# A change to a kernel

A Trainium2 kernel in Tile for eight cores. Each change is traced through the code before it is run; then its result is given, and at the end why.

## The inputs

From the reference program:

~~~python
kernel_name = 'mk_seq_postln_d1_jaxref_r8_ef3ef9'
_drawn_inputs = setup_float32
def setup_float32(seed: int=0):
    np.random.seed(seed)
    _w = jnp.asarray
    def _L0_attn_setup():
        import jax, jax.numpy as jnp
        import numpy as np
        HIDDEN = 512
        NHQ = 32
        NHKV = 8
        HEAD_DIM = HIDDEN // NHQ
        THETA = 10000.0
        def _rope(x, theta_base):
            b, h, s, d = x.shape
            inv_freq = 1.0 / theta_base ** (jnp.arange(0, d, 2, dtype=jnp.float32)[:d // 2] / d)
            freqs = jnp.arange(s, dtype=jnp.float32)[:, None] * inv_freq[None, :]
            cos = jnp.cos(freqs).astype(x.dtype)
            sin = jnp.sin(freqs).astype(x.dtype)
            x1, x2 = (x[..., :d // 2], x[..., d // 2:])
            return jnp.concatenate([x1 * cos - x2 * sin, x2 * cos + x1 * sin], axis=-1)
        key = jax.random.key(0)
        ks = jax.random.split(key, 5)
        std = 1.0 / np.sqrt(HIDDEN)
        x = jax.random.normal(ks[0], (2, 256, HIDDEN), dtype=jnp.float32)
        Wq = jax.random.normal(ks[1], (HIDDEN, HIDDEN), dtype=jnp.float32) * std
        Wk = jax.random.normal(ks[2], (HIDDEN, NHKV * HEAD_DIM), dtype=jnp.float32) * std
        Wv = jax.random.normal(ks[3], (HIDDEN, NHKV * HEAD_DIM), dtype=jnp.float32) * std
        Wo = jax.random.normal(ks[4], (HIDDEN, HIDDEN), dtype=jnp.float32) * std
        return {'x': x, 'Wq': Wq, 'Wk': Wk, 'Wv': Wv, 'Wo': Wo}
    _L0_attn_in = _L0_attn_setup()
    def _L0_ffn_setup():
        import jax, jax.numpy as jnp
        import numpy as np
        TOP_K = 2
        key = jax.random.key(0)
        k0, k1, k2 = jax.random.split(key, 3)
        B, S, D, H, E = (4, 256, 512, 512, 8)
        sc = 1.0 / np.sqrt(D).astype(np.float32)
        x = jax.random.normal(k0, (B, S, D), dtype=jnp.float32)
        W_gate = jax.random.normal(k1, (D, E), dtype=jnp.float32) * sc
        b_gate = jnp.zeros((E,), dtype=jnp.float32)
        W_e = jax.random.normal(k2, (E, D, H), dtype=jnp.float32) * sc
        b_e = jnp.zeros((E, H), dtype=jnp.float32)
        return {'x': x, 'W_gate': W_gate, 'b_gate': b_gate, 'W_e': W_e, 'b_e': b_e}
    _L0_ffn_in = _L0_ffn_setup()
    _d = {'L0_attn_x': _L0_attn_in['x'], 'L0_attn_Wq': _L0_attn_in['Wq'], 'L0_attn_Wk': _L0_attn_in['Wk'], 'L0_attn_Wv': _L0_attn_in['Wv'], 'L0_attn_Wo': _L0_attn_in['Wo'], 'L0_ffn_W_gate': _L0_ffn_in['W_gate'], 'L0_ffn_b_gate': _L0_ffn_in['b_gate'], 'L0_ffn_W_e': _L0_ffn_in['W_e'], 'L0_ffn_b_e': _L0_ffn_in['b_e']}
    _x0 = _d['L0_attn_x']
    _d['L0_attn_x'] = jax.random.normal(jax.random.fold_in(jax.random.key(0), 1), (2, 1024, 512), dtype=_x0.dtype)
    del _x0
    return _d
def setup_float32(seed=0):
    import zlib
    import numpy as np
    out = dict(_drawn_inputs(seed))
    spreads = {'L0_ffn_b_gate': (0.0, 0.1), 'L0_ffn_b_e': (0.0, 0.1)}
    factors = {}
    for name, (base, spread) in spreads.items():
        noise = np.random.default_rng([zlib.crc32(name.encode()), seed]).standard_normal(out[name].shape)
        drawn = base * np.exp(spread * noise) if base else spread * noise
        out[name] = jnp.asarray(drawn.astype(out[name].dtype))
    for name, factor in factors.items():
        out[name] = (out[name] * factor).astype(out[name].dtype)
    return out
def setup_inputs():
    return {k: jnp.asarray(v).astype(jnp.bfloat16) for k, v in setup_float32(0).items()}
~~~

## The kernel

This version passes the check below.

~~~python
from contextlib import ExitStack
import ml_dtypes
import numpy as np
import concourse.bass as bass
from concourse import mybir
from concourse.libnrt import PhysicalAddress, get_dma_mask_from_physical, logical_to_physical_core_id
BF = mybir.dt.bfloat16
F32 = mybir.dt.float32
F16 = mybir.dt.float16
ALU = mybir.AluOpType
ACTF = mybir.ActivationFunctionType
ENG = mybir.EngineType
AX = mybir.AxisListType
S, D, NH, NKV, HD, E = 1024, 512, 32, 8, 16, 8
P = 128
def input_shard_spec():
    return {"L0_attn_x": ("core_a", None, None)}
def _tables():
    inv = 1.0 / 10000.0 ** (np.arange(0, HD, 2, dtype=np.float32) / HD)
    fr = np.arange(S, dtype=np.float32)[:, None] * inv[None, :]
    cos, sin = np.cos(fr), np.sin(fr)
    cosf = np.concatenate([cos, cos], 1)
    sinf = np.concatenate([-sin, sin], 1)
    g = 32 * np.arange(4)[:, None, None] + np.arange(32)[None, None, :]
    tok = 4 * (128 * np.arange(2)[:, None, None, None] + g[None]) + np.arange(4)[None, None, :, None]
    kt = np.zeros((P, 2, 4, 4, 32), np.float32)
    for j in range(4):
        kt[32 * j:32 * j + 16] = np.moveaxis(cosf[tok], -1, 0)
        kt[32 * j + 16:32 * j + 32] = np.moveaxis(sinf[tok], -1, 0)
    qt = np.zeros((4, P, 2, 32), np.float32)
    for i in range(4):
        t = 4 * (128 * np.arange(2)[None, :] + np.arange(128)[:, None]) + i
        qt[i, :, :, :16] = cosf[t]
        qt[i, :, :, 16:] = sinf[t]
    mk = np.zeros((4, P, 32), np.float32)
    for i in range(4):
        for r in range(4):
            for g in range(32):
                mk[i, 32 * r + g] = (4 * g + r <= 4 * np.arange(32) + i)
    return kt.reshape(P, 1024), qt.reshape(4, P, 64), mk
def kernel(tc, ins, outs):
    nc = tc.nc
    x, out = ins["L0_attn_x"], outs[0]
    Wq, Wk, Wv, Wo = (ins["L0_attn_" + n] for n in ("Wq", "Wk", "Wv", "Wo"))
    Wg, bg, We, be = (ins["L0_ffn_" + n] for n in ("W_gate", "b_gate", "W_e", "b_e"))
    kt_np, qt_np, mk_np = _tables()
    bfnp = ml_dtypes.bfloat16
    ktab_d = nc.inline_tensor(kt_np.astype(np.float16), name="ktab")
    qtab_d = nc.inline_tensor(qt_np.astype(np.float32), name="qtab")
    mask_d = nc.inline_tensor(mk_np.astype(bfnp), name="cmask")
    id_np = np.concatenate([np.eye(P), np.tile(np.eye(64), (2, 1))], 1).astype(np.float32)
    id_d = nc.inline_tensor(id_np.astype(bfnp), name="ident")
    nbe_d = nc.dram_tensor("nbe_dram", [E, D], BF)
    pid = nc.partition_id()
    ii = pid & 3
    with ExitStack() as st:
        cst = st.enter_context(tc.sbuf_pool(name="cst", bufs=1))
        wk2 = st.enter_context(tc.sbuf_pool(name="wk2", bufs=2))
        ppool = st.enter_context(tc.sbuf_pool(name="pp", bufs=6))
        psS = st.enter_context(tc.psum_pool(name="psS", bufs=2))
        psO = st.enter_context(tc.psum_pool(name="psO", bufs=1))
        psM = st.enter_context(tc.psum_pool(name="psM", bufs=3))
        idf = cst.tile([P, P + 64], BF, name="ident_sb")
        ident = idf[:, 0:P]
        fold = idf[:, P:P + 64]
        x_sb = [cst.tile([P, 4, D], BF, name=f"x_sb{t}") for t in range(2)]
        Wk_sb = cst.tile([P, 4, 128], BF, name="Wk_sb")
        Wv_sb = cst.tile([P, 4, 128], BF, name="Wv_sb")
        Wq_sb = cst.tile([P, 4, D], BF, name="Wq_sb")
        ktab = cst.tile([P, 2, 512], F16, name="ktab_sb")
        qtab = cst.tile([P, 2, 32], F32, name="qtab_sb")
        mask = cst.tile([P, 32], BF, name="mask_sb")
        xod = cst.tile([P, 4, D], BF, name="xod")
        ones = cst.tile([P, P], BF, name="ones")
        Wo_sb = cst.tile([P, 4, D], BF, name="Wo_sb")
        Wg_sb = cst.tile([P, 4, E], BF, name="Wg_sb")
        We_sb = cst.tile([P, E, 4, D], BF, name="We_sb")
        bgb = cst.tile([P, E], BF, name="bgb")
        bE = cst.tile([E, D], BF, name="bE")
        nbE = cst.tile([E, D], BF, name="nbE")
        nb2 = cst.tile([P, 4, D], BF, name="nb2")
        warm = cst.tile([P, 512], BF, name="warm")
        scr = cst.tile([P, 1], F32, name="scr")
        mhalf = cst.tile([P, 1], F32, name="mhalf")
        half = cst.tile([P, 1], F32, name="half")
        nc.vector.memset(warm[:], 0.0)
        nc.vector.memset(mhalf[:], -0.5)
        xv = x.rearrange("o (t p r) d -> (o t) p (r d)", t=2, p=P, r=4)
        nc.sync.dma_start(out=x_sb[0][:].rearrange("p r d -> p (r d)"), in_=xv[0])
        nc.scalar.dma_start(out=idf[:], in_=id_d[:, :])
        nc.scalar.dma_start(out=Wk_sb[:], in_=Wk.rearrange("(p k) n -> p k n", p=P))
        nc.sync.dma_start(out=Wq_sb[:], in_=Wq.rearrange("(p k) n -> p k n", p=P))
        nc.scalar.dma_start(out=ktab[:].rearrange("p t n -> p (t n)"), in_=ktab_d[:, :])
        nc.scalar.dma_start(out=Wv_sb[:], in_=Wv.rearrange("(p k) n -> p k n", p=P))
        nc.sync.dma_start(out=qtab[:].rearrange("p t n -> p (t n)"), in_=qtab_d[bass.ds(ii, 1), :, :].rearrange("o p n -> (o p) n"))
        nc.sync.dma_start(out=mask[:], in_=mask_d[bass.ds(ii, 1), :, :].rearrange("o p n -> (o p) n"))
        nc.sync.dma_start(out=x_sb[1][:].rearrange("p r d -> p (r d)"), in_=xv[1])
        nc.sync.dma_start(out=Wo_sb[:], in_=Wo.rearrange("(p k) n -> p k n", p=P))
        xov = x.rearrange("o (s p r) d -> p (o s) r d", s=4, p=64, r=4)
        xon = xov[:, :, bass.ds(ii, 1), :].rearrange("p s r d -> p s (r d)")
        nc.sync.dma_start(out=xod[64:128], in_=xon)
        nc.sync.dma_start(out=xod[0:64], in_=xon)
        nc.sync.dma_start(out=Wg_sb[:], in_=Wg.rearrange("(p k) n -> p k n", p=P))
        nc.sync.dma_start(out=bE[:], in_=be[:, :])
        nc.sync.dma_start(out=bgb[:], in_=bg.rearrange("(o e) -> o e", o=1).to_broadcast([P, E]))
        for e in range(E):
            nc.sync.dma_start(out=We_sb[:, e], in_=We[e].rearrange("(p k) n -> p k n", p=P))
        def warmup(n):
            wps = psM.tile([P, 512], F32, name="wps", tag="m")
            for i in range(n):
                nc.tensor.matmul(wps[:], lhsT=warm[:, 0:P], rhs=warm[:], start=True, stop=True)
        Vaug = cst.tile([P, 8, 8, 32], BF, name="Vaug")
        WkE = cst.tile([P, 4, 8, 2, HD], BF, name="WkE")
        xT = [cst.tile([P, 4, 4, P], BF, name=f"xT{t}") for t in range(2)]
        KT = [cst.tile([P, 2, 4, P], BF, name=f"KT{t}") for t in range(2)]
        QT = [cst.tile([P, 2, 4, P], BF, name=f"QT{t}") for t in range(2)]
        WoC = cst.tile([P, 4, D], BF, name="WoC")
        mxd = cst.tile([P, 4, 64], BF, name="mxd")
        O_tok = [cst.tile([64, D], BF, name=f"O_tok{s}") for s in range(4)]
        wmean = cst.tile([P, 4], F32, name="wmean")
        xmean = cst.tile([P, 4, 2], F32, name="xmean")
        xhl = cst.tile([P, 4], F32, name="xhl")
        junk = cst.tile([P, D], BF, name="junk")
        land = [cst.tile([64, 8, n, D], BF, name=f"land{i}") for i, n in enumerate((3, 1))]
        groups = [list(range(8))]
        cc = st.enter_context(tc.collective(replica_groups=groups, shared_outs=[land[0][:], land[1][:]], sems=2))
        def x_tr(t, r, act):
            o = xT[t][:].rearrange("p k b (r g) -> p r k b g", r=4)
            ps = psM.tile([P, 4, P], BF, name="xps", tag="m")
            for k in range(4):
                nc.tensor.transpose(ps[:, k, :], x_sb[t][:, r, k::4], ident)
            eng = nc.scalar.copy if act else nc.vector.tensor_copy
            eng(out=o[:, r], in_=ps[:].rearrange("p k (b g) -> p k b g", b=4))
        qps, qab, qds = {}, {}, {}
        xqs_ = {}
        def xq_copy(t):
            xq = xqs_[t] = wk2.tile([P, 4, P], BF, name="xq")
            xqs = xT[t][:].rearrange("p k b (r g) -> p (k b) r g", r=4)[:, :, bass.ds(ii, 1), :]
            nc.vector.tensor_copy(out=xq[:].rearrange("p k (b g) -> p (k b) g", b=4), in_=xqs.rearrange("p c r g -> p c (r g)"))
        def q_proj(t):
            xq = xqs_[t]
            qps[t] = psM.tile([P, D], F32, name="qp", tag="m")
            for k in range(4):
                nc.tensor.matmul(qps[t][:], lhsT=xq[:, k], rhs=Wq_sb[:, k], start=k == 0, stop=k == 3)
        def q_rope(t, f):
            qa = wk2.tile([P, 16, HD], F32, name="qa")
            qb = wk2.tile([P, 16, HD], F32, name="qb")
            qd = qds[t, f] = wk2.tile([P, 4, 4, 2, HD], BF, name="qd")
            qpv = qps[t][:].rearrange("p (f h d) -> p f h d", f=2, h=16)[:, f]
            cosb = qtab[:, t, 0:16].unsqueeze(1).to_broadcast([P, 16, HD])
            s0 = qtab[:, t, 16:24].unsqueeze(1).to_broadcast([P, 16, 8])
            s1 = qtab[:, t, 24:32].unsqueeze(1).to_broadcast([P, 16, 8])
            nc.vector.tensor_tensor(out=qa[:], in0=qpv, in1=cosb, op=ALU.mult)
            nc.vector.tensor_tensor(out=qb[:, :, 0:8], in0=qpv[:, :, 8:16], in1=s0, op=ALU.mult)
            nc.vector.tensor_tensor(out=qb[:, :, 8:16], in0=qpv[:, :, 0:8], in1=s1, op=ALU.mult)
            nc.vector.tensor_tensor(out=qd[:, :, :, 0, :].rearrange("p q j d -> p j q d"),
                                    in0=qa[:].rearrange("p (j q) d -> p j q d", j=4),
                                    in1=qb[:].rearrange("p (j q) d -> p j q d", j=4), op=ALU.add)
            qdf = qd[:].rearrange("p q j c d -> p (q j) c d")
            nc.vector.tensor_copy(out=qdf[:, :, 1, :], in_=qdf[:, :, 0, :])
        def q_tr(t, f, act):
            qtp = psM.tile([P, 4, P], BF, name="qtp", tag="m")
            qdv = qds[t, f][:].rearrange("p q j c d -> p q (j c d)")
            for q in range(4):
                nc.tensor.transpose(qtp[:, q], qdv[:, q], ident)
            (nc.scalar.copy if act else nc.vector.tensor_copy)(out=QT[t][:, f], in_=qtp[:])
        def k_proj(t, hf):
            kp = psM.tile([P, 512], F32, name="kp", tag="m")
            for k in range(4):
                nc.tensor.matmul(kp[:], lhsT=WkE[:, k, 4 * hf:4 * hf + 4].rearrange("p g c d -> p (g c d)"),
                                 rhs=xT[t][:, k].rearrange("p r q -> p (r q)"), start=k == 0, stop=k == 3)
            nc.vector.tensor_tensor(out=KT[t][:, hf].rearrange("p r q -> p (r q)"), in0=kp[:], in1=ktab[:, t], op=ALU.mult)
        def v_proj(t):
            vp = psM.tile([P, 4, 128], F32, name="vp", tag="m")
            for jb in range(4):
                for k in range(4):
                    nc.tensor.matmul(vp[:, jb], lhsT=xT[t][:, k, jb], rhs=Wv_sb[:, k], start=k == 0, stop=k == 3)
            nc.vector.tensor_copy(out=Vaug[:, 4 * t:4 * t + 4, :, 0:16].rearrange("p j g d -> p (j g) d"),
                                  in_=vp[:].rearrange("p j (g d) -> p (j g) d", g=8))
        def wo_mean(k):
            nc.scalar.activation(out=junk[:], in_=Wo_sb[:, k], func=ACTF.Copy, scale=1.0 / D, accum_out=wmean[:, k:k + 1])
        def wo_center(k):
            nc.vector.tensor_scalar(out=WoC[:, k], in0=Wo_sb[:, k], scalar1=wmean[:, k:k + 1], scalar2=None, op0=ALU.subtract)
        def x_mean(s):
            bs = wk2.tile([P, 6], F32, name="xbs")
            nc.vector.bn_stats(out=bs[:], in_=xod[:, s])
            nc.vector.bn_aggr(out=xmean[:, s], in_=bs[:])
        def x_mean_split():
            hi = wk2.tile([P, 4], BF, name="xhi")
            nc.vector.tensor_scalar(out=hi[:], in0=xmean[:, :, 0], scalar1=-1.0, scalar2=None, op0=ALU.mult)
            nc.vector.tensor_copy(out=xhl[0:64], in_=hi[0:64])
            nc.vector.scalar_tensor_tensor(out=xhl[64:128], in0=xmean[64:128, :, 0], scalar=-1.0, in1=hi[64:128],
                                           op0=ALU.mult, op1=ALU.subtract)
            nc.gpsimd.tensor_tensor(out=mxd[:], in0=fold.unsqueeze(1).to_broadcast([P, 4, 64]),
                                    in1=xhl[:].unsqueeze(2).to_broadcast([P, 4, 64]), op=ALU.mult)
        pts, OTt = {}, {}
        def scores(g, on_dve=False):
            s, hf, pr = g
            t, h = divmod(s, 2)
            q0 = 64 * h
            dgl = pr == s
            nB = 32 if dgl else 64
            w = 64 + nB
            sps = []
            for jp in range(2):
                sp = psS.tile([P, 2, 512], F32, name="sp", tag="s")
                spv = sp[:, :, 0:4 * w].rearrange("p u (q n) -> p u q n", q=4)
                sps.append(spv)
                for b in range(2):
                    j = 2 * pr + b
                    tk, jb = divmod(j, 4)
                    o0, n = (0, 64) if b == 0 else (64, nB)
                    for u in range(2):
                        jj = 2 * jp + u
                        nc.tensor.matmul(spv[:, u, :, o0:o0 + n], lhsT=KT[tk][32 * jj:32 * jj + 32, hf, jb],
                                         rhs=QT[t][32 * jj:32 * jj + 32, hf, :, q0 + 64 - n:q0 + 64], start=True, stop=True)
            pts[g] = []
            for jp in range(2):
                pt = ppool.tile([P, 2, 4, 128], BF, name="pt")
                nc.scalar.activation(out=pt[:, :, :, 0:w], in_=sps[jp], func=ACTF.Exp, scale=0.25)
                if dgl:
                    pm = pt[:, :, :, 0:128].rearrange("p u q (b n) -> p (u q) b n", b=2)[:, :, :, 0:32]
                    (nc.vector if on_dve or jp == 1 else nc.gpsimd).tensor_tensor(out=pm, in0=pm, in1=mask[:].unsqueeze(1).unsqueeze(1).to_broadcast([P, 8, 2, 32]), op=ALU.mult)
                pts[g].append(pt)
        def pv(g):
            s, hf, pr = g
            nB = 32 if pr == s else 64
            if hf == 0 and pr == 0:
                OTt[s] = psO.tile([P, 2, 4, 64], F32, name="OTs")
            OT = OTt[s][:, hf]
            for b in range(2):
                j = 2 * pr + b
                o0, n = (0, 64) if b == 0 else (64, nB)
                for jj in range(4):
                    nc.tensor.matmul(OT[32 * jj:32 * jj + 32, :, 64 - n:64], lhsT=Vaug[:, j, 4 * hf + jj, :],
                                     rhs=pts[g][jj // 2][:, jj % 2, :, o0:o0 + n], start=j == 0, stop=j == 2 * s + 1)
        def o_fin(s, hf, act):
            ots = wk2.tile([P, 4, 64], BF, name="ots")
            (nc.scalar.copy if act else nc.vector.tensor_copy)(out=ots[:], in_=OTt[s][:, hf])
            def rest():
                otp = psM.tile([64, 4, 4, 32], BF, name="otp", tag="m")
                for q in range(4):
                    nc.tensor.transpose(otp[:, q].rearrange("p j c -> p (j c)"), ots[:, q], ident)
                rcp = wk2.tile([64, 4, 4, 1], F32, name="rcp")
                nc.vector.reciprocal(out=rcp[:], in_=otp[:, :, :, 16:17])
                ov = O_tok[s][:].rearrange("p (f j q d) -> p f q j d", f=2, j=4, q=4)
                nc.vector.tensor_tensor(out=ov[:, hf], in0=otp[:, :, :, 0:16], in1=rcp[:].to_broadcast([64, 4, 4, 16]), op=ALU.mult)
            return rest
        def ffn(s):
            y2 = land[s // 3][:, 0, s % 3]
            tail = s == 3
            v = {}
            def a():
                o2 = psM.tile([P, 4, 64], BF, name="o2", tag="m")
                for k in range(4):
                    nc.tensor.transpose(o2[:, k], O_tok[s][:, k::4], ident[0:64, 0:64])
                v["OTn"] = wk2.tile([P, 4, 64], BF, name="OTn")
                nc.vector.tensor_copy(out=v["OTn"][:], in_=o2[:])
            def b():
                sT = v["sT"] = psM.tile([P, 5, 64], F32, name="sT", tag="m")
                nc.tensor.matmul(sT[:, 0:4], lhsT=ones[:], rhs=mxd[:, s].unsqueeze(1).to_broadcast([P, 4, 64]), start=True, stop=False)
                for k in range(4):
                    nc.tensor.matmul(sT[:, k], lhsT=xod[0:64, s, k::4], rhs=ident[0:64, 0:64], start=False, stop=False)
                for k in range(4):
                    for c in range(4):
                        nc.tensor.matmul(sT[:, k], lhsT=WoC[:, c, k::4], rhs=v["OTn"][:, c], start=False, stop=k == 3 and c == 3)
                xh = v["xh"] = wk2.tile([P, 2, 4, 64], BF, name="xh")
                nc.vector.tensor_copy(out=xh[:, 0], in_=sT[:, 0:4])
                v["sq"] = wk2.tile([P, 4, 64], BF, name="sq")
                nc.scalar.activation(out=v["sq"][:], in_=sT[:, 0:4], func=ACTF.Square)
                nc.vector.tensor_tensor(out=xh[:, 1], in0=sT[:, 0:4], in1=xh[:, 0], op=ALU.subtract)
            def gate():
                lp = v["lp"] = psM.tile([P, E], F32, name="lp", tag="m")
                for k in range(4):
                    for h in range(2):
                        nc.tensor.matmul(v["sT"][64 * h:64 * h + 64, 4, 0:1], lhsT=v["sq"][:, k], rhs=ones[:, 0:1], start=k == 0, stop=k == 3)
                ve = v["ve"] = wk2.tile([P, 1], F32, name="ve")
                nc.vector.tensor_scalar(out=ve[:], in0=v["sT"][:, 4, 0:1], scalar1=1.0 / D, scalar2=1e-5, op0=ALU.mult, op1=ALU.add)
                sd = v["sd"] = wk2.tile([P, 1], F32, name="sd")
                nc.gpsimd.tensor_tensor(out=sd[:], in0=ve[:], in1=half[:], op=ALU.pow)
                for a_ in range(2):
                    for k in range(4):
                        for h in range(2):
                            nc.tensor.matmul(lp[64 * h:64 * h + 64, 0:E], lhsT=v["xh"][:, a_, k], rhs=Wg_sb[:, k],
                                             start=a_ == 0 and k == 0, stop=a_ == 1 and k == 3)
            def top2():
                lg = wk2.tile([P, E], F32, name="lg")
                nc.vector.scalar_tensor_tensor(out=lg[:], in0=bgb[:], scalar=v["sd"][:], in1=v["lp"][:, 0:E], op0=ALU.mult, op1=ALU.add)
                m8 = wk2.tile([P, 8], F32, name="m8")
                nc.vector.max(out=m8[:], in_=lg[:])
                nc.vector.memset(m8[:, 2:8], 3.0e38)
                lr = wk2.tile([P, E], F32, name="lr")
                nc.vector.match_replace(out=lr[:], in_to_replace=m8[:], in_values=lg[:], imm_value=-3.0e38)
                w = wk2.tile([P, E], F32, name="w")
                nc.vector.tensor_tensor(out=w[:], in0=lg[:], in1=lr[:], op=ALU.not_equal)
                v["wb"] = wk2.tile([64, E], BF, name="wb")
                nc.vector.tensor_scalar(out=v["wb"][:], in0=w[0:64], scalar1=v["sd"][0:64], scalar2=0.5, op0=ALU.mult, op1=ALU.mult)
                dg = v["dg"] = wk2.tile([P, 4, 64], BF, name="dg")
                for h in range(2):
                    hs = slice(64 * h, 64 * h + 64)
                    nc.gpsimd.tensor_tensor(out=dg[hs], in0=hfold[hs].unsqueeze(1).to_broadcast([64, 4, 64]),
                                            in1=w[hs, h::2].unsqueeze(2).to_broadcast([64, 4, 64]), op=ALU.mult)
            def z(p):
                zp = psM.tile([P, D], F32, name="zp", tag="m")
                for k in range(4):
                    for h in range(2):
                        nc.tensor.matmul(zp[64 * h:64 * h + 64], lhsT=v["xh"][:, 0, k], rhs=We_sb[:, 2 * p + h, k], start=k == 0, stop=k == 3)
                v["z", p] = zp
            def r(p):
                v["r", p] = ppool.tile([P, D], BF, name="r")
                nc.vector.scalar_tensor_tensor(out=v["r", p][:], in0=nb2[:, p], scalar=v["sd"][:], in1=v["z", p][:], op0=ALU.mult, op1=ALU.max)
            def y(p):
                nc.tensor.matmul(v["yp"][:], lhsT=v["dg"][:, p], rhs=v["r", p][:], start=False, stop=p == 3)
            def wbias():
                wtp = psM.tile([E, 64], BF, name="wtp", tag="m")
                nc.tensor.transpose(wtp[:], v["wb"][:], ident[0:64, 0:64])
                wT = v["wT"] = wk2.tile([E, 64], BF, name="wT")
                nc.vector.tensor_copy(out=wT[:], in_=wtp[:])
            def y0():
                yp = v["yp"] = psM.tile([64, D], F32, name="yp", tag="m")
                nc.tensor.matmul(yp[:], lhsT=v["wT"][:], rhs=bE[:], start=True, stop=False)
                for a_ in range(2):
                    for k in range(4):
                        nc.tensor.matmul(yp[:, k::4], lhsT=v["xh"][:, a_, k], rhs=ident, start=False, stop=False)
            def fin():
                y(3)
                yp = v["yp"]
                bs = wk2.tile([64, 6], F32, name="bs")
                mv = wk2.tile([64, 2], F32, name="mv")
                v2 = wk2.tile([64, 1], F32, name="v2")
                rs = wk2.tile([64, 1], F32, name="rs")
                nc.vector.bn_stats(out=bs[:], in_=yp[:])
                nc.vector.bn_aggr(out=mv[:], in_=bs[:])
                nc.vector.scalar_tensor_tensor(out=v2[:], in0=v["ve"][0:64], scalar=1e-5, in1=mv[:, 1:2], op0=ALU.mult, op1=ALU.add)
                nc.gpsimd.tensor_tensor(out=rs[:], in0=v2[:], in1=mhalf[0:64], op=ALU.pow)
                if tail:
                    nc.vector.tensor_scalar(out=y2, in0=yp[:], scalar1=mv[:, 0:1], scalar2=rs[:], op0=ALU.subtract, op1=ALU.mult)
                else:
                    nm = wk2.tile([64, 1], F32, name="nm")
                    nc.vector.scalar_tensor_tensor(out=nm[:], in0=mv[:, 0:1], scalar=-1.0, in1=rs[:], op0=ALU.mult, op1=ALU.mult)
                    v["nm"], v["rs"] = nm, rs
            def fin2():
                nc.scalar.activation(out=y2, in_=v["yp"][:], func=ACTF.Identity, bias=v["nm"][:], scale=v["rs"][:])
            L = lambda f, *a_: (lambda: f(*a_))
            return dict(a=a, b=b, gate=gate, top2=top2, wbias=wbias, y0=y0, fin=fin, fin2=fin2,
                        z0=L(z, 0), z1=L(z, 1), z2=L(z, 2), z3=L(z, 3), r0=L(r, 0), r1=L(r, 1), r2=L(r, 2), r3=L(r, 3),
                        c0=L(y, 0), c1=L(y, 1), c2=L(y, 2))
        ov = out.rearrange("b (s p i) d -> s p b i d", s=4, i=4)
        def send(g):
            segs = range(3) if g == 0 else range(3, 4)
            for arm in tc.SwitchCoreId([ENG.Pool, ENG.SP], n=128):
                rank = arm.logical % 8
                phys = [logical_to_physical_core_id(arm.logical - rank + r, arm.node_id_4) for r in range(8)]
                inc = sum(bin(get_dma_mask_from_physical(phys[r], phys[0])).count("1") for r in range(1, 8))
                if rank == 0:
                    cc.wait_entry_barrier(synchronizes=[land[g][:]])
                    cc.wait_inc(cc.sems[g], inc, acquire=[land[g][:]])
                    for s in segs:
                        for b in range(2):
                            nc.sync.dma_start(out=ov[s, :, b], in_=land[g][:, 4 * b:4 * b + 4, s % 3])
                else:
                    dst = PhysicalAddress.from_phys(logical_to_physical_core_id(arm.logical - rank, arm.node_id_4))
                    cc.remote_dma(land[g][:, rank], land[g][:, 0], remote_sem=cc.sems[g], pid=dst.pnc, routing_id=dst.rid,
                                  dma_engine_mask=get_dma_mask_from_physical(arm.pa.phys, dst.phys))
        hfold = cst.tile([P, 64], BF, name="hfold")
        grp = [(s, hf, pr) for s in range(4) for hf in range(2) for pr in range(s + 1)]
        F = [ffn(s) for s in range(4)]
        fill_a = {i: [] for i in range(20)}
        fill_b = {i: [] for i in range(20)}
        def pro(*items):
            return [lambda f=f, a=a: f(*a) for f, *a in items]
        def ff(s, names):
            return [F[s][n] for n in names.split()]
        fill_a[0] += pro((x_tr, 1, 0, False), (x_tr, 1, 1, False), (x_tr, 1, 2, False), (x_tr, 1, 3, False), (xq_copy, 1))
        fill_a[1] += pro((q_proj, 1), (q_rope, 1, 0), (k_proj, 1, 0))
        fill_b[1] += pro((q_rope, 1, 1))
        fill_a[2] += pro((q_tr, 1, 0, False), (k_proj, 1, 1))
        fill_b[2] += pro((x_mean, 0), (wo_center, 0), (wo_center, 1))
        fill_a[3] += pro((v_proj, 1), (q_tr, 1, 1, False))
        fill_b[3] += pro((x_mean, 1), (wo_center, 2), (wo_center, 3))
        fill_b[4] += pro((x_mean, 2), (x_mean, 3), (x_mean_split,))
        for s_, g0 in ((0, 4), (1, 9), (2, 14)):
            fill_b[g0] += ff(s_, "a")
            fill_a[g0 + 1] += ff(s_, "b")
            fill_a[g0 + 2] += ff(s_, "z0 gate")
            fill_a[g0 + 3] += ff(s_, "r0 top2 z1 r1")
            fill_b[g0 + 3] += ff(s_, "wbias")
            if s_ < 2:
                fill_a[g0 + 4] += ff(s_, "y0 z2 r2 c0 c1")
                fill_a[g0 + 5] += ff(s_, "z3 r3 c2 fin")
                fill_b[g0 + 5] += ff(s_, "fin2")
            else:
                fill_a[g0 + 4] += ff(s_, "y0 z2 r2 c0 z3 c1 r3")
                fill_a[g0 + 5] += ff(s_, "c2 fin fin2")
        with tc.manual_schedule(engines={ENG.PE, ENG.Activation, ENG.DVE, ENG.Pool}):
            nc.scalar.activation(out=scr[:], in_=mhalf[:], func=ACTF.Exp)
            nc.gpsimd.memset(Vaug[:, :, :, 16:32], 1.0)
            nc.gpsimd.memset(ones[:], 1.0)
            nc.gpsimd.memset(half[:], 0.5)
            warmup(9)
            nc.gpsimd.tensor_scalar(out=hfold[:], in0=fold, scalar1=0.5, scalar2=None, op0=ALU.mult)
            wkv = Wk_sb[:].rearrange("p k (g d) -> p (k g) d", g=8)
            we_ = WkE[:].rearrange("p k g c d -> p (k g) c d")
            nc.gpsimd.tensor_copy(out=we_[:, :, 0, :], in_=wkv)
            nc.gpsimd.tensor_copy(out=we_[:, :, 1, 0:8], in_=wkv[:, :, 8:16])
            nc.gpsimd.tensor_copy(out=we_[:, :, 1, 8:16], in_=wkv[:, :, 0:8])
            for r in range(4):
                x_tr(0, r, r % 2 == 1)
            xq_copy(0)
            q_proj(0)
            q_rope(0, 0)
            k_proj(0, 0)
            q_tr(0, 0, True)
            scores(grp[0])
            for k in range(4):
                wo_mean(k)
            v_proj(0)
            q_rope(0, 1)
            k_proj(0, 1)
            q_tr(0, 1, False)
            nc.vector.tensor_scalar(out=nbE[:], in0=bE[:], scalar1=-1.0, scalar2=None, op0=ALU.mult)
            nc.sync.dma_start(out=nbe_d[:, :], in_=nbE[:])
            nbv = nbe_d[:, :].rearrange("(q h) n -> h q n", h=2)
            for h in range(2):
                nc.sync.dma_start(out=nb2[64 * h:64 * h + 64], in_=nbv[h:h + 1].to_broadcast([64, 4, D]))
            rest = []
            for i, g in enumerate(grp):
                s, hf, pr = g
                if i + 1 < len(grp):
                    scores(grp[i + 1], i + 1 >= 18)
                for f in rest + fill_a[i]:
                    f()
                pv(g)
                rest = [o_fin(s, hf, s == 3 and hf == 1)] if pr == s else []
                for f in fill_b[i]:
                    f()
        with tc.manual_schedule(engines={ENG.PE, ENG.Activation, ENG.DVE}):
            send(0)
            for f in rest + ff(3, "a b z0 gate z1 r0 top2 r1 z2 wbias r2 y0 z3 c0 c1 r3 c2 fin"):
                f()
            send(1)
~~~

## The check

Each version is built for the chip and then run in the instruction-level simulator with its race detector on. The run must end, and the outputs must be finite and agree with the reference within bounds. A version can fail by a data race, a semaphore race, a deadlock, NaN or inf, wrong values, a read of memory that it has not written, or a refusal by the build. The simulator fills memory that was never written with NaN and refuses most reads of bytes that still belong to an earlier tile. Tile gives a tile its slot at its first write; tiles of one tag take their slots in the order in which the code first writes them, while other ready work may be reordered; a deadlock over slots is found when the kernel is built.

## Change 1, to the kernel above

~~~diff
--- before.py
+++ after.py
@@ -57,6 +57,7 @@
         cst = st.enter_context(tc.sbuf_pool(name="cst", bufs=1))
         wk2 = st.enter_context(tc.sbuf_pool(name="wk2", bufs=2))
         ppool = st.enter_context(tc.sbuf_pool(name="pp", bufs=6))
+        rpool = st.enter_context(tc.sbuf_pool(name="rp", bufs=6))
         psS = st.enter_context(tc.psum_pool(name="psS", bufs=2))
         psO = st.enter_context(tc.psum_pool(name="psO", bufs=1))
         psM = st.enter_context(tc.psum_pool(name="psM", bufs=3))
@@ -79,6 +80,7 @@
         bE = cst.tile([E, D], BF, name="bE")
         nbE = cst.tile([E, D], BF, name="nbE")
         nb2 = cst.tile([P, 4, D], BF, name="nb2")
+        nbF = cst.tile([P, E, D], BF, name="nbF")
         warm = cst.tile([P, 512], BF, name="warm")
         scr = cst.tile([P, 1], F32, name="scr")
         mhalf = cst.tile([P, 1], F32, name="mhalf")
@@ -118,12 +120,12 @@
         mxd = cst.tile([P, 4, 64], BF, name="mxd")
         O_tok = [cst.tile([64, D], BF, name=f"O_tok{s}") for s in range(4)]
         wmean = cst.tile([P, 4], F32, name="wmean")
-        xmean = cst.tile([P, 4, 2], F32, name="xmean")
+        xmean = cst.tile([P, 4], F32, name="xmean")
         xhl = cst.tile([P, 4], F32, name="xhl")
         junk = cst.tile([P, D], BF, name="junk")
-        land = [cst.tile([64, 8, n, D], BF, name=f"land{i}") for i, n in enumerate((3, 1))]
+        land = [cst.tile([P, 8, D], BF, name="land0")] + [cst.tile([64, 8, D], BF, name=f"land{i}") for i in (1, 2)]
         groups = [list(range(8))]
-        cc = st.enter_context(tc.collective(replica_groups=groups, shared_outs=[land[0][:], land[1][:]], sems=2))
+        cc = st.enter_context(tc.collective(replica_groups=groups, shared_outs=[l[:] for l in land], sems=2))
         def x_tr(t, r, act):
             o = xT[t][:].rearrange("p k b (r g) -> p r k b g", r=4)
             ps = psM.tile([P, 4, P], BF, name="xps", tag="m")
@@ -182,15 +184,12 @@
         def wo_center(k):
             nc.vector.tensor_scalar(out=WoC[:, k], in0=Wo_sb[:, k], scalar1=wmean[:, k:k + 1], scalar2=None, op0=ALU.subtract)
         def x_mean(s):
-            bs = wk2.tile([P, 6], F32, name="xbs")
-            nc.vector.bn_stats(out=bs[:], in_=xod[:, s])
-            nc.vector.bn_aggr(out=xmean[:, s], in_=bs[:])
+            nc.scalar.activation(out=junk[:], in_=xod[:, s], func=ACTF.Copy, scale=-1.0 / D, accum_out=xmean[:, s:s + 1])
         def x_mean_split():
             hi = wk2.tile([P, 4], BF, name="xhi")
-            nc.vector.tensor_scalar(out=hi[:], in0=xmean[:, :, 0], scalar1=-1.0, scalar2=None, op0=ALU.mult)
-            nc.vector.tensor_copy(out=xhl[0:64], in_=hi[0:64])
-            nc.vector.scalar_tensor_tensor(out=xhl[64:128], in0=xmean[64:128, :, 0], scalar=-1.0, in1=hi[64:128],
-                                           op0=ALU.mult, op1=ALU.subtract)
+            nc.gpsimd.tensor_copy(out=hi[:], in_=xmean[:])
+            nc.gpsimd.tensor_copy(out=xhl[0:64], in_=hi[0:64])
+            nc.gpsimd.tensor_tensor(out=xhl[64:128], in0=xmean[64:128], in1=hi[64:128], op=ALU.subtract)
             nc.gpsimd.tensor_tensor(out=mxd[:], in0=fold.unsqueeze(1).to_broadcast([P, 4, 64]),
                                     in1=xhl[:].unsqueeze(2).to_broadcast([P, 4, 64]), op=ALU.mult)
         pts, OTt = {}, {}
@@ -246,43 +245,49 @@
                 ov = O_tok[s][:].rearrange("p (f j q d) -> p f q j d", f=2, j=4, q=4)
                 nc.vector.tensor_tensor(out=ov[:, hf], in0=otp[:, :, :, 0:16], in1=rcp[:].to_broadcast([64, 4, 4, 16]), op=ALU.mult)
             return rest
-        def ffn(s):
-            y2 = land[s // 3][:, 0, s % 3]
-            tail = s == 3
+        def ffn(blk):
+            segs = (0, 1) if blk == 0 else (blk + 1,)
+            W = 64 * len(segs)
+            nz = E if blk == 0 else E // 2
+            outs_ = [slice(0, P)] if blk == 0 else [slice(0, 64), slice(64, P)]
+            y2 = land[blk][:, 0]
+            tail = blk == 2
             v = {}
             def a():
-                o2 = psM.tile([P, 4, 64], BF, name="o2", tag="m")
-                for k in range(4):
-                    nc.tensor.transpose(o2[:, k], O_tok[s][:, k::4], ident[0:64, 0:64])
-                v["OTn"] = wk2.tile([P, 4, 64], BF, name="OTn")
+                o2 = psM.tile([P, 4, W], BF, name="o2", tag="m")
+                for i, s in enumerate(segs):
+                    for k in range(4):
+                        nc.tensor.transpose(o2[:, k, 64 * i:64 * i + 64], O_tok[s][:, k::4], ident[0:64, 0:64])
+                v["OTn"] = wk2.tile([P, 4, W], BF, name="OTn")
                 nc.vector.tensor_copy(out=v["OTn"][:], in_=o2[:])
             def b():
-                sT = v["sT"] = psM.tile([P, 5, 64], F32, name="sT", tag="m")
-                nc.tensor.matmul(sT[:, 0:4], lhsT=ones[:], rhs=mxd[:, s].unsqueeze(1).to_broadcast([P, 4, 64]), start=True, stop=False)
-                for k in range(4):
-                    nc.tensor.matmul(sT[:, k], lhsT=xod[0:64, s, k::4], rhs=ident[0:64, 0:64], start=False, stop=False)
+                sT = v["sT"] = psM.tile([P, 4, W], F32, name="sT", tag="m")
+                for i, s in enumerate(segs):
+                    cs = slice(64 * i, 64 * i + 64)
+                    nc.tensor.matmul(sT[:, :, cs], lhsT=ones[:], rhs=mxd[:, s].unsqueeze(1).to_broadcast([P, 4, 64]), start=i == 0, stop=False)
+                    for k in range(4):
+                        nc.tensor.matmul(sT[:, k, cs], lhsT=xod[0:64, s, k::4], rhs=ident[0:64, 0:64], start=False, stop=False)
                 for k in range(4):
                     for c in range(4):
                         nc.tensor.matmul(sT[:, k], lhsT=WoC[:, c, k::4], rhs=v["OTn"][:, c], start=False, stop=k == 3 and c == 3)
-                xh = v["xh"] = wk2.tile([P, 2, 4, 64], BF, name="xh")
-                nc.vector.tensor_copy(out=xh[:, 0], in_=sT[:, 0:4])
-                v["sq"] = wk2.tile([P, 4, 64], BF, name="sq")
-                nc.scalar.activation(out=v["sq"][:], in_=sT[:, 0:4], func=ACTF.Square)
-                nc.vector.tensor_tensor(out=xh[:, 1], in0=sT[:, 0:4], in1=xh[:, 0], op=ALU.subtract)
+                xh = v["xh"] = wk2.tile([P, 2, 4, W], BF, name="xh")
+                nc.vector.tensor_copy(out=xh[:, 0], in_=sT[:])
+                v["sq"] = wk2.tile([P, 4, W], BF, name="sq")
+                nc.scalar.activation(out=v["sq"][:], in_=sT[:], func=ACTF.Square)
+                nc.vector.tensor_tensor(out=xh[:, 1], in0=sT[:], in1=xh[:, 0], op=ALU.subtract)
             def gate():
-                lp = v["lp"] = psM.tile([P, E], F32, name="lp", tag="m")
+                lp = v["lp"] = psM.tile([P, E + 1], F32, name="lp", tag="m")
                 for k in range(4):
-                    for h in range(2):
-                        nc.tensor.matmul(v["sT"][64 * h:64 * h + 64, 4, 0:1], lhsT=v["sq"][:, k], rhs=ones[:, 0:1], start=k == 0, stop=k == 3)
+                    for hs in outs_:
+                        nc.tensor.matmul(lp[hs, E:E + 1], lhsT=v["sq"][:, k], rhs=ones[:, 0:1], start=k == 0, stop=False)
+                for a_ in range(2):
+                    for k in range(4):
+                        for hs in outs_:
+                            nc.tensor.matmul(lp[hs, 0:E], lhsT=v["xh"][:, a_, k], rhs=Wg_sb[:, k], start=False, stop=a_ == 1 and k == 3)
                 ve = v["ve"] = wk2.tile([P, 1], F32, name="ve")
-                nc.vector.tensor_scalar(out=ve[:], in0=v["sT"][:, 4, 0:1], scalar1=1.0 / D, scalar2=1e-5, op0=ALU.mult, op1=ALU.add)
+                nc.vector.tensor_scalar(out=ve[:], in0=lp[:, E:E + 1], scalar1=1.0 / D, scalar2=1e-5, op0=ALU.mult, op1=ALU.add)
                 sd = v["sd"] = wk2.tile([P, 1], F32, name="sd")
                 nc.gpsimd.tensor_tensor(out=sd[:], in0=ve[:], in1=half[:], op=ALU.pow)
-                for a_ in range(2):
-                    for k in range(4):
-                        for h in range(2):
-                            nc.tensor.matmul(lp[64 * h:64 * h + 64, 0:E], lhsT=v["xh"][:, a_, k], rhs=Wg_sb[:, k],
-                                             start=a_ == 0 and k == 0, stop=a_ == 1 and k == 3)
             def top2():
                 lg = wk2.tile([P, E], F32, name="lg")
                 nc.vector.scalar_tensor_tensor(out=lg[:], in0=bgb[:], scalar=v["sd"][:], in1=v["lp"][:, 0:E], op0=ALU.mult, op1=ALU.add)
@@ -293,105 +298,105 @@
                 nc.vector.match_replace(out=lr[:], in_to_replace=m8[:], in_values=lg[:], imm_value=-3.0e38)
                 w = wk2.tile([P, E], F32, name="w")
                 nc.vector.tensor_tensor(out=w[:], in0=lg[:], in1=lr[:], op=ALU.not_equal)
-                v["wb"] = wk2.tile([64, E], BF, name="wb")
-                nc.vector.tensor_scalar(out=v["wb"][:], in0=w[0:64], scalar1=v["sd"][0:64], scalar2=0.5, op0=ALU.mult, op1=ALU.mult)
-                dg = v["dg"] = wk2.tile([P, 4, 64], BF, name="dg")
-                for h in range(2):
-                    hs = slice(64 * h, 64 * h + 64)
-                    nc.gpsimd.tensor_tensor(out=dg[hs], in0=hfold[hs].unsqueeze(1).to_broadcast([64, 4, 64]),
-                                            in1=w[hs, h::2].unsqueeze(2).to_broadcast([64, 4, 64]), op=ALU.mult)
+                v["wb"] = wk2.tile([W, E], BF, name="wb")
+                nc.vector.tensor_scalar(out=v["wb"][:], in0=w[0:W], scalar1=v["sd"][0:W], scalar2=0.5, op0=ALU.mult, op1=ALU.mult)
+                dg = v["dg"] = wk2.tile([P, nz, W], BF, name="dg")
+                if blk == 0:
+                    for e in range(0, E, 2):
+                        nc.gpsimd.tensor_tensor(out=dg[:, e:e + 2], in0=hident[:].unsqueeze(1).to_broadcast([P, 2, P]),
+                                                in1=w[:, e:e + 2].unsqueeze(2).to_broadcast([P, 2, P]), op=ALU.mult)
+                else:
+                    for h, hs in enumerate(outs_):
+                        nc.gpsimd.tensor_tensor(out=dg[hs], in0=hfold[hs].unsqueeze(1).to_broadcast([64, 4, 64]),
+                                                in1=w[hs, h::2].unsqueeze(2).to_broadcast([64, 4, 64]), op=ALU.mult)
             def z(p):
                 zp = psM.tile([P, D], F32, name="zp", tag="m")
                 for k in range(4):
-                    for h in range(2):
-                        nc.tensor.matmul(zp[64 * h:64 * h + 64], lhsT=v["xh"][:, 0, k], rhs=We_sb[:, 2 * p + h, k], start=k == 0, stop=k == 3)
+                    for h, hs in enumerate(outs_):
+                        nc.tensor.matmul(zp[hs], lhsT=v["xh"][:, 0, k], rhs=We_sb[:, len(outs_) * p + h, k], start=k == 0, stop=k == 3)
                 v["z", p] = zp
             def r(p):
-                v["r", p] = ppool.tile([P, D], BF, name="r")
-                nc.vector.scalar_tensor_tensor(out=v["r", p][:], in0=nb2[:, p], scalar=v["sd"][:], in1=v["z", p][:], op0=ALU.mult, op1=ALU.max)
+                v["r", p] = rpool.tile([P, D], BF, name="r")
+                nc.vector.scalar_tensor_tensor(out=v["r", p][:], in0=(nbF if blk == 0 else nb2)[:, p], scalar=v["sd"][:], in1=v["z", p][:],
+                                               op0=ALU.mult, op1=ALU.max)
             def y(p):
-                nc.tensor.matmul(v["yp"][:], lhsT=v["dg"][:, p], rhs=v["r", p][:], start=False, stop=p == 3)
+                nc.tensor.matmul(v["yp"][:], lhsT=v["dg"][:, p], rhs=v["r", p][:], start=False, stop=p == nz - 1)
             def wbias():
-                wtp = psM.tile([E, 64], BF, name="wtp", tag="m")
-                nc.tensor.transpose(wtp[:], v["wb"][:], ident[0:64, 0:64])
-                wT = v["wT"] = wk2.tile([E, 64], BF, name="wT")
+                wtp = psM.tile([E, W], BF, name="wtp", tag="m")
+                nc.tensor.transpose(wtp[:], v["wb"][:], ident[0:W, 0:W])
+                wT = v["wT"] = wk2.tile([E, W], BF, name="wT")
                 nc.vector.tensor_copy(out=wT[:], in_=wtp[:])
             def y0():
-                yp = v["yp"] = psM.tile([64, D], F32, name="yp", tag="m")
+                yp = v["yp"] = psM.tile([W, D], F32, name="yp", tag="m")
                 nc.tensor.matmul(yp[:], lhsT=v["wT"][:], rhs=bE[:], start=True, stop=False)
                 for a_ in range(2):
                     for k in range(4):
                         nc.tensor.matmul(yp[:, k::4], lhsT=v["xh"][:, a_, k], rhs=ident, start=False, stop=False)
             def fin():
-                y(3)
                 yp = v["yp"]
-                bs = wk2.tile([64, 6], F32, name="bs")
-                mv = wk2.tile([64, 2], F32, name="mv")
-                v2 = wk2.tile([64, 1], F32, name="v2")
-                rs = wk2.tile([64, 1], F32, name="rs")
+                bs = wk2.tile([W, 6], F32, name="bs")
+                mv = v["mv"] = wk2.tile([W, 2], F32, name="mv")
+                v2 = wk2.tile([W, 1], F32, name="v2")
+                rs = v["rs"] = wk2.tile([W, 1], F32, name="rs")
                 nc.vector.bn_stats(out=bs[:], in_=yp[:])
                 nc.vector.bn_aggr(out=mv[:], in_=bs[:])
-                nc.vector.scalar_tensor_tensor(out=v2[:], in0=v["ve"][0:64], scalar=1e-5, in1=mv[:, 1:2], op0=ALU.mult, op1=ALU.add)
-                nc.gpsimd.tensor_tensor(out=rs[:], in0=v2[:], in1=mhalf[0:64], op=ALU.pow)
-                if tail:
-                    nc.vector.tensor_scalar(out=y2, in0=yp[:], scalar1=mv[:, 0:1], scalar2=rs[:], op0=ALU.subtract, op1=ALU.mult)
-                else:
-                    nm = wk2.tile([64, 1], F32, name="nm")
-                    nc.vector.scalar_tensor_tensor(out=nm[:], in0=mv[:, 0:1], scalar=-1.0, in1=rs[:], op0=ALU.mult, op1=ALU.mult)
-                    v["nm"], v["rs"] = nm, rs
+                nc.vector.scalar_tensor_tensor(out=v2[:], in0=v["ve"][0:W], scalar=1e-5, in1=mv[:, 1:2], op0=ALU.mult, op1=ALU.add)
+                nc.gpsimd.tensor_tensor(out=rs[:], in0=v2[:], in1=mhalf[0:W], op=ALU.pow)
             def fin2():
-                nc.scalar.activation(out=y2, in_=v["yp"][:], func=ACTF.Identity, bias=v["nm"][:], scale=v["rs"][:])
+                nc.vector.tensor_scalar(out=y2, in0=v["yp"][:], scalar1=v["mv"][:, 0:1], scalar2=v["rs"][:], op0=ALU.subtract, op1=ALU.mult)
             L = lambda f, *a_: (lambda: f(*a_))
-            return dict(a=a, b=b, gate=gate, top2=top2, wbias=wbias, y0=y0, fin=fin, fin2=fin2,
-                        z0=L(z, 0), z1=L(z, 1), z2=L(z, 2), z3=L(z, 3), r0=L(r, 0), r1=L(r, 1), r2=L(r, 2), r3=L(r, 3),
-                        c0=L(y, 0), c1=L(y, 1), c2=L(y, 2))
-        ov = out.rearrange("b (s p i) d -> s p b i d", s=4, i=4)
+            d = dict(a=a, b=b, gate=gate, top2=top2, wbias=wbias, y0=y0, fin=fin, fin2=fin2)
+            for p in range(nz):
+                d.update({f"z{p}": L(z, p), f"r{p}": L(r, p), f"c{p}": L(y, p)})
+            return d
+        ov = out.rearrange("b (c i) d -> b c i d", i=4)
+        crange = (slice(0, 128), slice(128, 192), slice(192, 256))
         def send(g):
-            segs = range(3) if g == 0 else range(3, 4)
+            blks = (0, 1) if g == 0 else (2,)
             for arm in tc.SwitchCoreId([ENG.Pool, ENG.SP], n=128):
                 rank = arm.logical % 8
                 phys = [logical_to_physical_core_id(arm.logical - rank + r, arm.node_id_4) for r in range(8)]
-                inc = sum(bin(get_dma_mask_from_physical(phys[r], phys[0])).count("1") for r in range(1, 8))
+                inc = sum(bin(get_dma_mask_from_physical(phys[r], phys[0])).count("1") for r in range(1, 8)) * len(blks)
                 if rank == 0:
-                    cc.wait_entry_barrier(synchronizes=[land[g][:]])
-                    cc.wait_inc(cc.sems[g], inc, acquire=[land[g][:]])
-                    for s in segs:
+                    bufs = [land[k][:] for k in blks]
+                    cc.wait_entry_barrier(synchronizes=bufs)
+                    cc.wait_inc(cc.sems[g], inc, acquire=bufs)
+                    for k in blks:
                         for b in range(2):
-                            nc.sync.dma_start(out=ov[s, :, b], in_=land[g][:, 4 * b:4 * b + 4, s % 3])
+                            nc.sync.dma_start(out=ov[b, crange[k]], in_=land[k][:, 4 * b:4 * b + 4])
                 else:
                     dst = PhysicalAddress.from_phys(logical_to_physical_core_id(arm.logical - rank, arm.node_id_4))
-                    cc.remote_dma(land[g][:, rank], land[g][:, 0], remote_sem=cc.sems[g], pid=dst.pnc, routing_id=dst.rid,
-                                  dma_engine_mask=get_dma_mask_from_physical(arm.pa.phys, dst.phys))
+                    for k in blks:
+                        cc.remote_dma(land[k][:, rank], land[k][:, 0], remote_sem=cc.sems[g], pid=dst.pnc, routing_id=dst.rid,
+                                      dma_engine_mask=get_dma_mask_from_physical(arm.pa.phys, dst.phys))
         hfold = cst.tile([P, 64], BF, name="hfold")
+        hident = cst.tile([P, P], BF, name="hident")
         grp = [(s, hf, pr) for s in range(4) for hf in range(2) for pr in range(s + 1)]
-        F = [ffn(s) for s in range(4)]
-        fill_a = {i: [] for i in range(20)}
-        fill_b = {i: [] for i in range(20)}
-        def pro(*items):
-            return [lambda f=f, a=a: f(*a) for f, *a in items]
-        def ff(s, names):
-            return [F[s][n] for n in names.split()]
-        fill_a[0] += pro((x_tr, 1, 0, False), (x_tr, 1, 1, False), (x_tr, 1, 2, False), (x_tr, 1, 3, False), (xq_copy, 1))
-        fill_a[1] += pro((q_proj, 1), (q_rope, 1, 0), (k_proj, 1, 0))
-        fill_b[1] += pro((q_rope, 1, 1))
-        fill_a[2] += pro((q_tr, 1, 0, False), (k_proj, 1, 1))
-        fill_b[2] += pro((x_mean, 0), (wo_center, 0), (wo_center, 1))
-        fill_a[3] += pro((v_proj, 1), (q_tr, 1, 1, False))
-        fill_b[3] += pro((x_mean, 1), (wo_center, 2), (wo_center, 3))
-        fill_b[4] += pro((x_mean, 2), (x_mean, 3), (x_mean_split,))
-        for s_, g0 in ((0, 4), (1, 9), (2, 14)):
-            fill_b[g0] += ff(s_, "a")
-            fill_a[g0 + 1] += ff(s_, "b")
-            fill_a[g0 + 2] += ff(s_, "z0 gate")
-            fill_a[g0 + 3] += ff(s_, "r0 top2 z1 r1")
-            fill_b[g0 + 3] += ff(s_, "wbias")
-            if s_ < 2:
-                fill_a[g0 + 4] += ff(s_, "y0 z2 r2 c0 c1")
-                fill_a[g0 + 5] += ff(s_, "z3 r3 c2 fin")
-                fill_b[g0 + 5] += ff(s_, "fin2")
-            else:
-                fill_a[g0 + 4] += ff(s_, "y0 z2 r2 c0 z3 c1 r3")
-                fill_a[g0 + 5] += ff(s_, "c2 fin fin2")
+        F = [ffn(k) for k in range(3)]
+        plan = {}
+        def pro(slot, *items):
+            plan.setdefault(slot, []).extend([lambda f=f, a=a: f(*a) for f, *a in items])
+        def ff(slot, k, names):
+            plan.setdefault(slot, []).extend([F[k][n] for n in names.split()])
+        pro("0a", (x_tr, 1, 0, False), (x_tr, 1, 1, True), (x_tr, 1, 2, False), (x_tr, 1, 3, True), (xq_copy, 1))
+        pro("1a", (q_proj, 1), (q_rope, 1, 0))
+        pro("1b", (k_proj, 1, 0), (q_rope, 1, 1))
+        pro("2a", (q_tr, 1, 0, False))
+        pro("2b", (k_proj, 1, 1))
+        pro("3a", (q_tr, 1, 1, False))
+        pro("3b", (v_proj, 1))
+        pro("4b", (wo_center, 0), (wo_center, 1), (x_mean_split,))
+        pro("5b", (wo_center, 2), (wo_center, 3))
+        for i in range(4):
+            pro(f"{i}x", (x_mean, i))
+        for slot, k, names in (
+                ("6b", 0, "a"), ("7a", 0, "b"), ("7b", 0, "z0"), ("8a", 0, "gate"), ("8b", 0, "z1 r0 top2"),
+                ("9a", 0, "r1 z2"), ("9b", 0, "z3 r2"), ("10a", 0, "wbias r3 z4"), ("10b", 0, "y0 c0 c1 r4"),
+                ("11a", 0, "c2 z5 c3"), ("11b", 0, "r5 c4"), ("12a", 0, "z6"), ("12b", 0, "c5 r6 z7"), ("13a", 0, "r7 c6"),
+                ("13b", 0, "c7 fin"), ("14b", 0, "fin2"),
+                ("14a", 1, "a"), ("14b", 1, "b"), ("15a", 1, "z0"), ("15b", 1, "gate"), ("16a", 1, "z1 r0 top2 r1"), ("16b", 1, "z2 r2"),
+                ("17a", 1, "wbias"), ("17b", 1, "y0 c0 c1"), ("18a", 1, "z3 r3 c2"), ("18b", 1, "c3 fin"), ("19b", 1, "fin2")):
+            ff(slot, k, names)
         with tc.manual_schedule(engines={ENG.PE, ENG.Activation, ENG.DVE, ENG.Pool}):
             nc.scalar.activation(out=scr[:], in_=mhalf[:], func=ACTF.Exp)
             nc.gpsimd.memset(Vaug[:, :, :, 16:32], 1.0)
@@ -399,6 +404,7 @@
             nc.gpsimd.memset(half[:], 0.5)
             warmup(9)
             nc.gpsimd.tensor_scalar(out=hfold[:], in0=fold, scalar1=0.5, scalar2=None, op0=ALU.mult)
+            nc.gpsimd.tensor_scalar(out=hident[:], in0=ident, scalar1=0.5, scalar2=None, op0=ALU.mult)
             wkv = Wk_sb[:].rearrange("p k (g d) -> p (k g) d", g=8)
             we_ = WkE[:].rearrange("p k g c d -> p (k g) c d")
             nc.gpsimd.tensor_copy(out=we_[:, :, 0, :], in_=wkv)
@@ -421,6 +427,7 @@
             nc.vector.tensor_scalar(out=nbE[:], in0=bE[:], scalar1=-1.0, scalar2=None, op0=ALU.mult)
             nc.sync.dma_start(out=nbe_d[:, :], in_=nbE[:])
             nbv = nbe_d[:, :].rearrange("(q h) n -> h q n", h=2)
+            nc.sync.dma_start(out=nbF[:], in_=nbe_d[:, :].unsqueeze(0).to_broadcast([P, E, D]))
             for h in range(2):
                 nc.sync.dma_start(out=nb2[64 * h:64 * h + 64], in_=nbv[h:h + 1].to_broadcast([64, 4, D]))
             rest = []
@@ -428,14 +435,14 @@
                 s, hf, pr = g
                 if i + 1 < len(grp):
                     scores(grp[i + 1], i + 1 >= 18)
-                for f in rest + fill_a[i]:
+                for f in plan.get(f"{i}x", []) + rest + plan.get(f"{i}a", []):
                     f()
                 pv(g)
                 rest = [o_fin(s, hf, s == 3 and hf == 1)] if pr == s else []
-                for f in fill_b[i]:
+                for f in plan.get(f"{i}b", []):
                     f()
         with tc.manual_schedule(engines={ENG.PE, ENG.Activation, ENG.DVE}):
             send(0)
-            for f in rest + ff(3, "a b z0 gate z1 r0 top2 r1 z2 wbias r2 y0 z3 c0 c1 r3 c2 fin"):
+            for f in rest + [F[2][n] for n in "a b z0 gate z1 r0 top2 r1 z2 wbias r2 y0 z3 c0 c1 r3 c2 c3 fin fin2".split()]:
                 f()
             send(1)
~~~

### Trace

1. Hunks in order.
 - New pool `rp`, six buffers, for tile `r`.
 - New `nbF` [P,8,512] BF. `xmean` becomes [P,4].
 - `land` becomes three tiles: [128,8,512], then two of [64,8,512]. `shared_outs` lists three; `sems=2` stays.
 - `x_mean` moves to ScalarE with `accum_out`, and `x_mean_split` to Pool.
 - `ffn(blk)` covers segments (0,1), (2), (3) with W = 128, 64, 64. `sT` is [P,4,W] and `lp` is [P,9]. The sum of squares moves from `sT` to column 8 of `lp`.
 - `fin2` runs on VectorE.
 - `send` moves one or two tiles under one semaphore. The output view is `b (c i) d`.
 - The schedule becomes `plan`, with slots x, a and b. `hident` is new, and one DMA fills `nbF`.

2. Row means. `accum_out=xmean[:, s:s + 1]` with `scale=-1.0 / D` gives -mean in fp32. The old code stored +mean and multiplied by -1. Now `hi` is bf16(-mean), and `xhl[64:128]` is -mean minus `hi`, the same residual. Slots 0x to 3x write columns 0 to 3, and `x_mean_split` in 4b reads all four. `junk` is written only on ScalarE. The Pool operands are all SBUF, which respects the Trainium skill's rule (PSUM page) that GpSimd cannot touch PSUM.

3. Is WoC ready? `wo_center` runs for k=0,1 in 4b and k=2,3 in 5b. `wo_mean` ran in the prologue. Its first reader is `b` of block 0 in 7a, so all four slices exist by then.

4. Is O_tok ready? `rest` is made at i = 0, 1, 3, 5, 8, 11, 15, 19 and run one trip later. O_tok[0] is complete at i=2 and O_tok[1] at i=6 before 6b, where block 0's `a` reads both. O_tok[2] completes at i=12, and block 1's `a` is in 14a. O_tok[3] completes in the tail's leading `rest`.

5. Accumulation in `sT`. For W=128 the tile is 4*128*4 = 2048 bytes, exactly one bank. Segment 0's ones matmul has `start=i == 0` and clears the bank's bits. Does segment 1, with start False, add onto stale data? Its columns 64 to 127 of each k were not written since that clear, so their bits are clear and it overwrites. By the Trainium skill (PSUM page) a matmul without the first flag overwrites where the bit is clear. A second start would have cleared segment 0's bits, and there is none. The WoC matmuls then add over all 128 columns.

6. Accumulation in `lp`. Block 0: `lp[0:128, 8:9]` starts at k=0, then adds for k=1..3. Columns 0 to 7 are first written with start False on clear bits, then added to. Blocks 1 and 2: partitions 0-63 and 64-127 each start on their own two quadrants before any gate write there. `ve` reads column 8 only after every gate matmul. That column's own matmuls never carry stop; the page gives the stop flag no hardware effect, and the kernel already reads `sT` slices 0 to 2 with stop only on slice 3.

7. Can three `m` slots deadlock? Live tiles by program order, block 0:
 - 7a: sT, whose reads end in `b`; 7b: zp0; 8a: lp in the freed o2 slot.
 - 8b: zp1, making zp0, lp, zp1, three; r0 and top2 free two.
 - 9: otp beside zp1; r1 frees zp1; then z2 and z3, two.
 - 10a: r2 is done, so z3 and wtp; r3; z4. 10b: yp beside z4.
 - 11: yp, z5. 12: yp with otp, then z6; r6 precedes z7. 13a: r7. 14a: o2 beside yp.
 - 14b was registered `fin2` first, then block 1's `b`, so yp is read before sT is written.

 Block 1: at i=16 the tiles are zp0, lp, otp, three; sT's readers came in 14b. After otp, z1 gives zp0, lp, zp1, then r0 and top2 free two. From 17b there are yp and z3. Tail: zp0, lp, zp1, then z2 with wtp, then yp with z3. No fourth live tile appears.

8. Early slots: at i=1, otp precedes `qp`; in 1b, `kp` stands beside `qp`, and `q_rope(1,1)` ends `qp`. Two `qd` tiles, (1,0) and (1,1), fill two buffers until `q_tr` in 2a and 3a. KT[1] is complete in 2b, before scores(8) at i=7; Vaug's second half is written in 3b, before pv(8); QT[1] half 1 is written in 3a, before scores(9).

9. Pool `rp`: before c0 in 10b, r0 to r3 are live. Then r4 follows c1, r5 follows c3, r6 follows c5, and r7 precedes c6. At most four of six are live. In `wk2`, `ve`, `sd`, `xh` and `dg` of block 0 end by 14b, and block 1 takes the other buffer.

10. Expert arithmetic. Block 0: `len(outs_) * p + h` = p, `nbF[:, p]` is minus bias p, and `dg[:, p]` is 0.5*w on the 128-wide diagonal from `hident`. c0 to c7 all appear, with stop at 7. Block 1: experts 2p+h, `nb2` and `dg[hs]` agree as before. c3 is now listed explicitly, since `fin` lost `y(3)`: 18b and the tail both contain it.

11. Who writes the new names? `nbF` is filled from `nbe_d` after the DMA that writes `nbe_d`, the same source `nb2` already reads; a broadcast source is legal. `hident` is written by Pool after `warmup`, before top2 in 8b. `mv` and `rs` are stored in `v` by `fin`, before `fin2`.

12. Output and semaphores. Block 0's partition 64*i+p is c = 0..127; the old token s*256+4p+i equals 4c+i. `crange` places blocks at 0, 128 and 192. Receiver slot 4b+i matches. Each sender issues two DMAs on `sems[0]`, and the receiver waits for `inc * len(blks)`. Can a partial set meet that wait? The value is the whole sum from seven senders and both blocks, so it cannot. Both tiles are in `synchronizes` and `acquire`. Block 2 uses `sems[1]`. The internals of `remote_dma` are not printed.

13. Space: `nbF` adds 8 KiB, `land` falls from 32 to 24 KiB, and the doubled `wk2` tiles add about 7 KiB. The rough total, about 170 KiB, lies far under 208. PSUM stays at 4+1+3 banks.

14. No fault survived. The riskiest new access is segment 1's start-False write into `sT`, closed by `start=i == 0` clearing the whole bank. Next is the doubled remote DMA on one semaphore, closed by `* len(blks)`. The version is expected to pass, with residual doubt over the collective helpers.

Verdict before the run: it passes the check (chance of passing: 83 in 100).

### Result

The version passed the check.

## Why change 1 passed

A near version deadlocked:

~~~text
concourse.bass_interp.DeadlockException: Deadlock detected!
Tile otp_768 (needed by I-769, InstMatmult from kernel.py::242) is waiting for a slot of tag 'm' of pool 'psM' (bufs=3); all of that tag's slots are held by lp_722, zp_703, zp_749.
If the tiles on a line above must be live at the same time, raise bufs= for their tag or give some of them another tag.
Core 0, ins I-770, InstMatmult from kernel.py::242 deadlocked waiting for instruction I-769, InstMatmult from kernel.py::242 to start in instruction I-770
Core 0, ins I-771, InstMatmult from kernel.py::242 deadlocked waiting for instruction I-770, InstMatmult from kernel.py::242 to start in instruction I-771
[cut]
~~~

From that version to this one:

~~~diff
--- before.py
+++ after.py
@@ -391,6 +391,6 @@
             pro(f"{i}x", (x_mean, i))
         for slot, k, names in (
-                ("6b", 0, "a"), ("7a", 0, "b"), ("7b", 0, "z0"), ("8a", 0, "gate"), ("8b", 0, "z1"),
-                ("9a", 0, "r0 top2 r1 z2"), ("9b", 0, "z3 r2"), ("10a", 0, "wbias r3 z4"), ("10b", 0, "y0 c0 c1 r4"),
+                ("6b", 0, "a"), ("7a", 0, "b"), ("7b", 0, "z0"), ("8a", 0, "gate"), ("8b", 0, "z1 r0 top2"),
+                ("9a", 0, "r1 z2"), ("9b", 0, "z3 r2"), ("10a", 0, "wbias r3 z4"), ("10b", 0, "y0 c0 c1 r4"),
                 ("11a", 0, "c2 z5 c3"), ("11b", 0, "r5 c4"), ("12a", 0, "z6"), ("12b", 0, "c5 r6 z7"), ("13a", 0, "r7 c6"),
                 ("13b", 0, "c7 fin"), ("14b", 0, "fin2"),
~~~

The place most likely to break was the three-slot tag `m` of `psM` at trip 9. At the end of trip 8, pv of group 8 finishes half 0 of segment 2, so `rest` becomes an `o_fin` closure. Trip 9 runs it before the "9a" items, and it allocates `otp`.

By then three tiles were written: `zp` of z0 (7b), `lp` (8a) and `zp` of z1 (8b). The line `("8b", 0, "z1 r0 top2")` keeps this right: `r0` is the last reader of the first `zp` and `top2` the last of `lp`, so two slots can free before `otp`.

The near version had `("8b", 0, "z1")` and put `r0 top2 r1` in 9a, after `rest`. Its message names exactly those holders: `lp_722, zp_703, zp_749`, with `otp_768` waiting. The cycle is likely this: under `tc.manual_schedule` VectorE keeps code order, so `r0` and `top2` sit behind the `reciprocal` that reads `otp`. I-770 and I-771 merely queue behind I-769.

The deciding rule comes from the message and code: a tag's slot frees only after its tile's last use, so under `tc.manual_schedule` no fourth tile may be first written before the last readers of the three when those sit behind a reader of the fourth in their engine's code order.

The trace in hindsight. Step 7 decided it: at 8b it records "zp0, lp, zp1, three; r0 and top2 free two" and at trip 9 only `otp` beside zp1; that `otp` is the near version's failing point. Recounted, the later trips also hold at most three live `m` tiles. The pass settles the doubts on `sT` and `lp` accumulation, the two sends on `cc.sems[0]` and the space total for the checker. Step 12 rests on `remote_dma` internals that are not printed, and says so. The chip itself: not run.

To carry over. When fillers are moved between slots of a hand-ordered schedule, list the live tiles of each PSUM tag at every trip, counting the deferred closure that runs first. Check that a last reader precedes the tile that would exceed `bufs`.
